# A change to a kernel

A Trainium2 kernel in raw Bass. Each change is traced through the code before it is run; then its result is given, and at the end why.

## The inputs

The reference program's inputs, by name, type and shape:

~~~text
x: float32 [50000, 128]
src: int32 [25000]
dst: int32 [25000]
edge_attr_32: float32 [25000, 32]
node_vec: float32 [50000]
L0_gnn_mW1: float32 [290, 128]
L0_gnn_mb1: float32 [128]
L0_gnn_mW2: float32 [128, 128]
L0_gnn_mb2: float32 [128]
L0_gnn_uW1: float32 [257, 128]
L0_gnn_ub1: float32 [128]
L0_gnn_uW2: float32 [128, 128]
L0_gnn_ub2: float32 [128]
L0_gnn_ln_gamma: float32 [128]
L0_gnn_ln_beta: float32 [128]
~~~

## The kernel

This version passes the check below. Parts that the changes do not touch are left out, as marked.

~~~python
from contextlib import ExitStack
import concourse.bass as bass
from concourse import mybir
P = 128
H = 128
EDGE_DIM = 32
NODES = 50000
EDGES = 25000
EPS = 1e-5
E_TILES = 4
E_STEP = E_TILES * P
EDGE_STEPS = -(-EDGES // E_STEP)
EDGES_PAD = EDGE_STEPS * E_STEP
N_TILES = 8
N_STEP = N_TILES * P
NODE_STEPS = -(-NODES // N_STEP)
NODES_PAD = NODE_STEPS * N_STEP
DUMMY = NODES_PAD
TABLE_ROWS = NODES_PAD + P
ROW = 1 + H
FEAT = 1 + EDGE_DIM + 1
SRC_ROW = 1 + EDGE_DIM + ROW
RING = 4
NEAR = 1024
SCATTER_LAG = 5
NODE_LAG = 7
ZERO_ROWS = 2048
ZERO_DMAS = NODES_PAD // ZERO_ROWS
CLEAR_ITS = 6
ZERO_REACH = 7
N_PARTS = 9 * N_TILES
PART_GROUPS = 1 + -(-NODE_STEPS // N_TILES)
ZERO_FIRST = 5
assert ZERO_REACH * N_STEP + NEAR <= ZERO_FIRST * ZERO_ROWS
MAGIC = 0x5F3759DF
NEWTON = 3
C_IDENT, C_LOWER, C_DUMMY, C_PLACE = 0, P, 2 * P, 2 * P + 1
EDGE_COLS = EDGES_PAD // P
C_COLS = C_PLACE + EDGE_COLS
WHOLE, EDGES_ONLY, NODES_ONLY = "whole", "edges", "nodes"
def wait(eng, semaphore, count):
    if isinstance(count, int) and count <= 0:
        return
    eng.wait_ge(semaphore, count)
def wait_apart(eng, semaphore, count, passed):
    if isinstance(count, int) and count <= 0:
        return
    eng.wait_ge(semaphore, count)
    eng.sem_inc(passed, 1)
class Step:
    def __init__(self, n, phase, quarter):
        self.n = n
        self.slot = phase % RING
        self.fills4 = quarter + phase // RING
        self.half = phase % 2
        self.fills2 = 2 * quarter + phase // 2
class Iteration:
    def __init__(self, mode, phase, quarter):
        self.mode = mode
        self.phase, self.quarter = phase, quarter
        self.n = RING * quarter + phase
        self.edges, self.nodes = mode != NODES_ONLY, mode != EDGES_ONLY
        self.lag = NODE_LAG if mode == WHOLE else 2
    def _step(self, shift, steps, present):
        n = self.n + shift
        if not present or (isinstance(n, int) and not 0 <= n < steps):
            return None
        return Step(n, self.phase + shift, self.quarter)
    def edge(self, shift):
        return self._step(shift, EDGE_STEPS, self.edges)
    def node(self, shift):
        return self._step(shift - self.lag, NODE_STEPS, self.nodes)
    def edges_upto(self, shift):
        if not self.edges:
            return EDGE_STEPS
        n = self.n + shift + 1
        return min(max(n, 0), EDGE_STEPS) if isinstance(n, int) else n
    def nodes_upto(self, shift):
        if not self.nodes:
            return 0
        n = self.n - self.lag + shift + 1
        return min(max(n, 0), NODE_STEPS) if isinstance(n, int) else n
    def stats_before(self):
        return self.n + (EDGE_STEPS if self.mode == NODES_ONLY else 0)
PIPELINES = {WHOLE: (NODE_LAG + 6, EDGE_STEPS - 2, NODE_STEPS + NODE_LAG + 4),
             EDGES_ONLY: (SCATTER_LAG + 4, EDGE_STEPS - 2, EDGE_STEPS + SCATTER_LAG),
             NODES_ONLY: (8, NODE_STEPS - 2, NODE_STEPS + 6)}
def run_pipeline(eng, mode, body):
    first, last, total = PIPELINES[mode]
    first = -(-first // RING)
    last = last // RING
    for n in range(first * RING):
        body(Iteration(mode, n % RING, n // RING))
    with eng.Fori(first, last) as quarter:
        for phase in range(RING):
            body(Iteration(mode, phase, quarter))
    for n in range(last * RING, total):
        body(Iteration(mode, n % RING, n // RING))
def gnn_layer(nc, rows, ends, dst_place, attr, node_vec, mW1, mb1, mW2, mb2, uW1, ub1, uW2, ub2,
              gamma, beta, consts, out):
    f32, bf16, i32 = mybir.dt.float32, mybir.dt.bfloat16, mybir.dt.int32
    ALU, ACT, AX = mybir.AluOpType, mybir.ActivationFunctionType, mybir.AxisListType
# ... lines 103 to 107 left out
    table = nc.dram_tensor("table", (TABLE_ROWS, H), f32, kind="Internal").ap()
    table_v = table[0:NODES_PAD, :].rearrange("(s p j) f -> s p (j f)", p=P, j=N_TILES)
    ctx = ExitStack()
    with ctx:
        def sb(name, shape, dt=f32):
            return ctx.enter_context(nc.sbuf_tensor(name, shape, dt))
        def pb(name, shape, dt=f32):
            return ctx.enter_context(nc.psum_tensor(name, shape, dt))
        def sem(name):
            return ctx.enter_context(nc.semaphore(name))
        const = sb("const_sb", [P, C_COLS])
        ident, lower = const[:, C_IDENT:C_IDENT + P], const[:, C_LOWER:C_LOWER + P]
        dummy_row, place = const[:, C_DUMMY:C_DUMMY + 1], const[:, C_PLACE:C_PLACE + EDGE_COLS]
        ident_b = sb("ident_b", [P, P], bf16)
        w_src, w_dst, w_feat = sb("w_src", [P, H]), sb("w_dst", [P, H]), sb("w_feat", [FEAT, H])
        w_node, w_agg, w_msg, w_msg_t = sb("w_node", [P, H]), sb("w_agg", [P, H]), sb("w_msg", [P, H]), sb("w_msg_t", [P, H])
        w_fold, w_out = sb("w_fold", [P, H]), sb("w_out", [P, H])
        mb1_col, ub1_col, mb2_col, w_coord_col = (sb(n, [P, 1]) for n in ("mb1_col", "ub1_col", "mb2_col", "w_coord_col"))
        gamma_b, beta_b = sb("gamma_b", [P, 1, H]), sb("beta_b", [P, 1, H])
        bias_rest = sb("bias_rest", [1, 2, 3, H])
        bias_part = sb("bias_part", [1, 2, 3, H], bf16)
        bias_rows = sb("bias_rows", [96, 2, H], bf16)
        ones_rows = sb("ones_rows", [96, P], bf16)
        coord = sb("coord", [P, NODE_STEPS, N_TILES])
        coord_rest = sb("coord_rest", [P, NODE_STEPS, N_TILES])
# ... lines 133 to 145 left out
        dst_in = [sb(f"dst_in{b}", [P, E_TILES, ROW]) for b in range(RING)]
        ends_norm = [sb(f"ends_norm{b}", [P, 2 * E_TILES, H]) for b in range(2)]
        ends_t, feat_t = sb("ends_t", [P, 2 * E_STEP]), sb("feat_t", [FEAT, E_STEP])
        hidden_e, msg, sums = sb("hidden_e", [P, E_STEP]), sb("msg", [P, E_STEP]), [sb(f"sums{b}", [P, E_TILES, H]) for b in range(RING)]
        equal = [sb(f"equal{b}", [P, E_TILES, P]) for b in range(RING)]
        upto, own_off = sb("upto", [P, E_TILES]), sb("own_off", [P, E_TILES])
        row_off = sb("row_off", [P, E_TILES])
        table_row = [sb(f"table_row{b}", [P, E_TILES], i32) for b in range(RING)]
        x_in = [sb(f"x_in{b}", [P, N_TILES, ROW]) for b in range(RING)]
        agg_in = [sb(f"agg_in{b}", [P, N_TILES, H]) for b in range(2)]
        x_norm = [sb(f"x_norm{b}", [P, N_TILES, H]) for b in range(2)]
        x_beta = [sb(f"x_beta{b}", [P, N_TILES, H]) for b in range(RING)]
        h_t, hidden_n = sb("h_t", [P, N_STEP]), sb("hidden_n", [P, N_STEP])
        y_norm = [sb(f"y_norm{b}", [P, N_TILES, H]) for b in range(2)]
        scaled = sb("scaled", [P, N_TILES, H])
        y_out = [sb(f"y_out{b}", [P, N_TILES, H]) for b in range(2)]
        NS = 3 * N_TILES
        stats = sb("stats", [P, NS, 6])
        s_add, s_sub, s_m2, s_m2s, s_sq, var = (
            sb(n, [P, NS]) for n in ("s_add", "s_sub", "s_m2", "s_m2s", "s_sq", "var"))
        guess = sb("guess", [P, NS], i32)
        root = [sb(f"root{n}", [P, NS]) for n in range(NEWTON)]
        root_a, root_b = sb("root_a", [P, NS]), sb("root_b", [P, NS])
        mean = [sb(f"mean{b}", [P, NS]) for b in range(RING)]
        rstd = [sb(f"rstd{b}", [P, NS]) for b in range(RING)]
        minus = [sb(f"minus{b}", [P, NS]) for b in range(RING)]
        ps_t = pb("ps_t", [P, N_STEP])
        ps_hid = pb("ps_hid", [P, N_STEP])
        ps_upd = pb("ps_upd", [P, N_STEP])
        ps_e = pb("ps_e", [P, E_STEP])
        ps_f = pb("ps_f", [P, E_STEP])
        sp_passed, pool_passed = sem("sp_passed"), sem("pool_passed")
        consts_loaded, weights_loaded = sem("consts_loaded"), sem("weights_loaded")
# ... lines 179 to 190 left out
        ends_transposed, ends_copied = sem("ends_transposed"), sem("ends_copied")
        hidden_e_summed, hidden_e_ready = sem("hidden_e_summed"), sem("hidden_e_ready")
        msg_summed, msg_ready = sem("msg_summed"), sem("msg_ready")
        equal_ready, rows_ready, row_ops = sem("equal_ready"), sem("rows_ready"), sem("row_ops")
        sums_summed, sums_ready = sem("sums_summed"), sem("sums_ready")
        scattered = sem("scattered")
        x_beta_ready, x_norm_ready = sem("x_beta_ready"), sem("x_norm_ready")
        x_transposed, x_copied = sem("x_transposed"), sem("x_copied")
        hidden_n_summed, hidden_n_ready = sem("hidden_n_summed"), sem("hidden_n_ready")
        update_summed, y_norm_ready = sem("update_summed"), sem("y_norm_ready")
# ... lines 201 to 203 left out
        def near_flag(eng):
            eng.wait_ge(near_known, 1)
            return eng.value_load(near[0:1, 0:1], min_val=0, max_val=1)
        N_WEIGHTS = 16
        @block.sync
        def _(sp):
# ... lines 210 to 227 left out
            def load_edges(s):
                b = s.slot
                wait_apart(sp, gathered[b], s.fills4 * 32 * E_TILES, sp_passed)
                wait_apart(sp, rows_ready, s.n - RING + 1, sp_passed)
                wait_apart(sp, ends_transposed, s.n - RING + 1, sp_passed)
                sp.dma_start(end_idx[b][:, :, :].rearrange("p t c -> p (t c)"), ends_v[s.n]).then_inc(edge_loaded[b], 16)
                sp.dma_start(dst_row[b][:, :], dst_v[bass.ds(s.n, 1), :].broadcast_to([P, E_STEP])).then_inc(edge_loaded[b], 16)
                sp.dma_start(src_in[b][:, :, 1:1 + EDGE_DIM], attr_v[s.n]).then_inc(edge_loaded[b], 16)
            def load_nodes(k):
                b = k.slot
                wait_apart(sp, x_norm_ready, k.n - RING + 1, sp_passed)
                wait_apart(sp, x_beta_ready, k.n - RING + 1, sp_passed)
                sp.dma_start(x_in[b][:, :, :].rearrange("p j f -> p (j f)"), rows_v[k.n]).then_inc(x_loaded[b], 16)
            def body(it):
                if isinstance(it.n, int) and it.n == 0:
                    for s in (it.edge(0), it.edge(1)):
                        if s:
                            load_edges(s)
                if s := it.edge(2):
                    load_edges(s)
                if isinstance(it.n, int) and it.n == 0:
                    for k in (it.node(0), it.node(1)):
                        if k:
                            load_nodes(k)
                if k := it.node(2):
                    load_nodes(k)
                if k := it.node(0):
                    b = k.half
                    reach = k.n + 2 if it.mode == WHOLE else EDGE_STEPS
                    wait_apart(sp, scattered, 16 * E_TILES * (min(reach, EDGE_STEPS) if isinstance(reach, int) else reach), sp_passed)
                    wait_apart(sp, hidden_n_summed, k.n - 1, sp_passed)
                    sp.dma_start(agg_in[b][:, :, :].rearrange("p j f -> p (j f)"), table_v[k.n]).then_inc(agg_loaded[b], 16)
                if k := it.node(-4):
                    b = k.half
                    wait_apart(sp, out_ready, k.n + 1, sp_passed)
                    sp.dma_start(out_v[k.n], y_out[b][:, :, :].rearrange("p j f -> p (j f)")).then_inc(stored[b], 16)
# ... lines 264 to 272 left out
        def _(pool):
            nc.gpsimd.memset(zeros[:, :], 0.0).then_inc(zeros_made, 1)
            def gather(s, t, side, dst):
                nc.gpsimd.indirect_dma_start(
                    out=dst, out_offset=None, in_=rows,
                    in_offset=bass.IndirectOffsetOnAxis(ap=end_idx[s.slot][:, t, side:side + 1], axis=0),
                ).then_inc(gathered[s.slot], 16)
            def body(it):
                new, old = it.edge(0), it.edge(-SCATTER_LAG)
                if new:
                    wait_apart(pool, edge_loaded[new.slot], (new.fills4 + 1) * 48, pool_passed)
                    wait_apart(pool, ends_norm_ready, new.n - RING + 1, pool_passed)
                    wait_apart(pool, ends_transposed, new.n - RING + 1, pool_passed)
                for t in range(E_TILES):
                    if new:
                        gather(new, t, 0, src_in[new.slot][:, t, 1 + EDGE_DIM:SRC_ROW])
                        gather(new, t, 1, dst_in[new.slot][:, t, :])
                    if old:
                        if t == 0:
                            wait_apart(pool, sums_ready, old.n + 1, pool_passed)
                            wait_apart(pool, rows_ready, old.n + 1, pool_passed)
                            if isinstance(old.n, int) and old.n == 0:
                                pool.wait_ge(zero_first, 16 * (ZERO_FIRST + 1))
                            if isinstance(old.n, int) and old.n == (ZERO_REACH if it.mode == WHOLE else 0):
                                pool.wait_ge(zero_rest, 16 * (ZERO_DMAS - ZERO_FIRST))
                        wait_apart(pool, scattered, 16 * (E_TILES * old.n + t), pool_passed)
                        nc.gpsimd.indirect_dma_start(
                            out=table, out_offset=bass.IndirectOffsetOnAxis(ap=table_row[old.slot][:, t:t + 1], axis=0),
                            in_=sums[old.slot][:, t, :], in_offset=None, compute_op=ALU.add,
                        ).then_inc(scattered, 16)
            flag = near_flag(pool)
            with pool.If(flag > 0):
                run_pipeline(pool, WHOLE, body)
            with pool.Else():
                run_pipeline(pool, EDGES_ONLY, body)
            pool.wait_ge(scattered, 16 * E_TILES * EDGE_STEPS)
        @block.tensor
        def _(pe):
            def cols(t):
                return slice(t * P, (t + 1) * P)
            pe.wait_ge(consts_loaded, 32)
            pe.wait_ge(off_most_ready, 1)
            nc.tensor.transpose(ps_f[0:1, 0:P], off_most[:, :], ident).then_inc(off_row_ready, 1)
            pe.wait_ge(weights_loaded, 16 * N_WEIGHTS)
            nc.tensor.transpose(ps_e[:, 0:P], w_msg[:, :], ident).then_inc(weights_multiplied, 1)
            pe.wait_ge(weights_copied, 1)
            nc.tensor.matmul(ps_hid[:, 0:P], w_msg_t[:, :], w_agg[:, :], start=True, stop=True)
            nc.tensor.matmul(ps_upd[0:1, 0:P], mb2_col[:, :], w_agg[:, :], start=True, stop=True).then_inc(weights_multiplied, 1)
            pe.wait_ge(parts_ready, 1)
            for g in range(PART_GROUPS):
                if g >= 2:
                    pe.wait_ge(parts_copied, g - 1)
                bank = (ps_t[0:N_PARTS, 0:E_STEP] if g % 2 == 0 else ps_t[0:N_PARTS, E_STEP:N_STEP]).bitcast(bf16)
                for j in range(N_TILES):
                    if g == 0:
                        last = nc.tensor.transpose(bank[:, cols(j)], wc_cols[:, j, :, :, :].rearrange("p j a w -> p (j a w)"), ident_b[:, :])
                    elif (k := (g - 1) * N_TILES + j) < NODE_STEPS:
                        last = nc.tensor.transpose(bank[:, cols(j)], coord_part[:, k, :, :, :].rearrange("p j a w -> p (j a w)"), ident_b[:, :])
                last.then_inc(parts_transposed, 1)
            pe.wait_ge(parts_copied, PART_GROUPS)
            pe.wait_ge(setup_ready, 1)
            pe.wait_ge(bias_spread, 1)
            def body(it):
                k, e, old = it.node(0), it.edge(-2), it.edge(-3)
                if k:
                    pe.wait_ge(x_norm_ready, k.n + 1)
                    wait(pe, x_copied, k.n)
                    wait(pe, ends_copied, it.edges_upto(-3))
                    for j in range(N_TILES):
                        last = nc.tensor.transpose(ps_t[:, cols(j)], x_norm[k.half][:, j, :], ident)
                    last.then_inc(x_transposed, 1)
                if old:
                    pe.wait_ge(hidden_e_ready, old.n + 1)
                    for t in range(E_TILES):
                        nc.tensor.matmul(ps_e[:, cols(t)], ones_rows[:, :], bias_rows[:, 0, :], start=True, stop=False)
                        last = nc.tensor.matmul(ps_e[:, cols(t)], hidden_e[:, cols(t)], w_fold[:, :], start=False, stop=True)
                    last.then_inc(msg_summed, 1)
                if e:
                    pe.wait_ge(ends_norm_ready, e.n + 1)
                    wait(pe, ends_copied, e.n)
                    wait(pe, x_copied, it.nodes_upto(0))
                    for t in range(2 * E_TILES):
                        nc.tensor.transpose(ps_t[:, cols(t)], ends_norm[e.half][:, t, :], ident)
                    pe.wait_ge(edge_loaded[e.slot], (e.fills4 + 1) * 48)
                    pe.wait_ge(gathered[e.slot], (e.fills4 + 1) * 32 * E_TILES)
                    pe.wait_ge(feat_joined, e.n + 1)
                    wait(pe, sums_ready, e.n - 1)
                    for t in range(E_TILES):
                        last = nc.tensor.transpose(ps_f[:, cols(t)], src_in[e.slot][:, t, 0:P], ident)
                    last.then_inc(ends_transposed, 1)
                if k:
                    pe.wait_ge(x_copied, k.n + 1)
                    wait(pe, hidden_n_ready, k.n)
                    pe.wait_ge(agg_loaded[k.half], 16 * (k.fills2 + 1))
                    for j in range(N_TILES):
                        if j % E_TILES == 0:
                            bank = slice(j * P, j * P + E_STEP)
                            nc.tensor.matmul(ps_hid[:, bank], w_node[:, :], h_t[:, bank], start=True, stop=False)
                        nc.tensor.matmul(ps_hid[:, cols(j)], wc_rows[:, j, :], coord_t[:, k.n, :], start=False, stop=False)
                        last = nc.tensor.matmul(ps_hid[:, cols(j)], agg_in[k.half][:, j, :], ident, is_transpose=True,
                                                start=False, stop=j % E_TILES == E_TILES - 1)
                    last.then_inc(hidden_n_summed, 1)
                if e:
                    pe.wait_ge(ends_copied, e.n + 1)
                    wait(pe, msg_ready, e.n)
                    nc.tensor.matmul(ps_e[:, :], w_src[:, :], ends_t[:, 0:E_STEP], start=True, stop=False)
                    nc.tensor.matmul(ps_e[:, :], w_dst[:, :], ends_t[:, E_STEP:], start=False, stop=False)
                    nc.tensor.matmul(ps_e[:, :], w_feat[:, :], feat_t[:, :], start=False, stop=True).then_inc(hidden_e_summed, 1)
                if old:
                    pe.wait_ge(msg_ready, old.n + 1)
                    pe.wait_ge(equal_ready, old.n + 1)
                    wait(pe, ends_copied, it.edges_upto(-2))
                    for t in range(E_TILES):
                        last = nc.tensor.matmul(ps_f[:, cols(t)], equal[old.slot][:, t, :], msg[:, cols(t)], start=True, stop=True)
                    last.then_inc(sums_summed, 1)
                if k:
                    pe.wait_ge(hidden_n_ready, k.n + 1)
                    wait(pe, y_norm_ready, k.n)
                    for j in range(N_TILES):
                        nc.tensor.matmul(ps_upd[:, cols(j)], ones_rows[:, :], bias_rows[:, 1, :], start=True, stop=False)
                        nc.tensor.matmul(ps_upd[:, cols(j)], hidden_n[:, cols(j)], w_out[:, :], start=False, stop=False)
                        last = nc.tensor.matmul(ps_upd[:, cols(j)], h_t[:, cols(j)], ident, is_transpose=True, start=False, stop=True)
                    last.then_inc(update_summed, 1)
            flag = near_flag(pe)
            with pe.If(flag > 0):
                run_pipeline(pe, WHOLE, body)
            with pe.Else():
                run_pipeline(pe, EDGES_ONLY, body)
                run_pipeline(pe, NODES_ONLY, body)
        @block.scalar
        def _(act):
            act.wait_ge(weights_multiplied, 1)
            nc.scalar.activation(w_msg_t[:, :], ps_e[:, 0:P], ACT.Copy).then_inc(weights_copied, 1)
            act.wait_ge(weights_multiplied, 2)
            nc.scalar.activation(w_fold[:, :], ps_hid[:, 0:P], ACT.Copy)
            nc.scalar.activation(bias_rest[0:1, 0, 0, :], ps_upd[0:1, 0:P], ACT.Copy).then_inc(weights_copied, 1)
            for g in range(PART_GROUPS):
                act.wait_ge(parts_transposed, g + 1)
                bank = (ps_t[0:N_PARTS, 0:E_STEP] if g % 2 == 0 else ps_t[0:N_PARTS, E_STEP:N_STEP]).bitcast(bf16)
                if g == 0:
                    dst, n = wc_rows[:, :, :], N_TILES
                else:
                    n = min(N_TILES, NODE_STEPS - (g - 1) * N_TILES)
                    dst = coord_t[:, (g - 1) * N_TILES:(g - 1) * N_TILES + n, :]
                nc.scalar.activation(dst.rearrange("q j p -> q (j p)"), bank[:, 0:n * P], ACT.Copy).then_inc(parts_copied, 1)
            act.wait_ge(setup_ready, 1)
            for w in range(3):
                last = nc.scalar.activation(bias_rows[32 * w:32 * w + 1, :, :], bias_part[0:1, :, w, :], ACT.Copy)
            last.then_inc(bias_spread, 1)
            def clear(first, rows_each, done):
                act.dma_start(table[first:first + P * rows_each, :].rearrange("(p r) f -> p (r f)", p=P),
                              zeros[:, 0:rows_each * H]).then_inc(done, 16)
            def body(it):
                if it.edges and isinstance(it.n, int) and it.n < CLEAR_ITS:
                    if it.n == 0:
                        act.wait_ge(zeros_made, 1)
                        tail = ZERO_DMAS * ZERO_ROWS
                        clear(tail, (TABLE_ROWS - tail) // P, zero_first)
                    for z in range(it.n * ZERO_DMAS // CLEAR_ITS, (it.n + 1) * ZERO_DMAS // CLEAR_ITS):
                        clear(z * ZERO_ROWS, ZERO_ROWS // P, zero_first if z < ZERO_FIRST else zero_rest)
                k, e, old, new, nxt, prev = it.node(0), it.edge(-2), it.edge(-3), it.edge(-1), it.node(1), it.node(-1)
                def norm_edges(tiles):
                    for c in tiles:
                        t = c % E_TILES
                        source = src_in[new.slot][:, t, FEAT:] if c < E_TILES else dst_in[new.slot][:, t, 1:]
                        last = nc.scalar.activation(ends_norm[new.half][:, c, :], source, ACT.Identity,
                                                    bias=minus[was][:, c:c + 1], scale=rstd[was][:, c:c + 1])
                    return last
                def norm_nodes(tiles):
                    for j in tiles:
                        c = 2 * E_TILES + j
                        last = nc.scalar.activation(x_norm[nxt.half][:, j, :], x_in[nxt.slot][:, j, 1:], ACT.Identity,
                                                    bias=minus[was][:, c:c + 1], scale=rstd[was][:, c:c + 1])
                    return last
                now, was = it.phase, (it.phase - 1) % RING
                if k:
                    act.wait_ge(x_transposed, k.n + 1)
                    wait(act, update_summed, k.n)
                    nc.scalar.activation(h_t[:, :], ps_t[:, :], ACT.Relu).then_inc(x_copied, 1)
                if new:
                    act.wait_ge(rstd_ready, it.stats_before())
                    act.wait_ge(gathered[new.slot], (new.fills4 + 1) * 32 * E_TILES)
                    wait(act, ends_transposed, new.n - 1)
                    norm_edges(range(E_TILES))
                if old:
                    act.wait_ge(msg_summed, old.n + 1)
                    wait(act, sums_summed, old.n)
                    nc.scalar.activation(msg[:, :], ps_e[:, :], ACT.Copy).then_inc(msg_ready, 1)
                if e:
                    act.wait_ge(ends_transposed, e.n + 1)
                    wait(act, hidden_e_summed, e.n)
                    nc.scalar.activation(ends_t[:, :], ps_t[:, :], ACT.Relu)
                    nc.scalar.activation(feat_t[:, :], ps_f[0:FEAT, :], ACT.Copy).then_inc(ends_copied, 1)
                if new:
                    norm_edges(range(E_TILES, 2 * E_TILES)).then_inc(ends_norm_ready, 1)
                if k:
                    act.wait_ge(hidden_n_summed, k.n + 1)
                    wait(act, update_summed, k.n)
                    nc.scalar.activation(hidden_n[:, :], ps_hid[:, :], ACT.Silu, bias=ub1_col[:, :]).then_inc(hidden_n_ready, 1)
                if nxt:
                    act.wait_ge(rstd_ready, it.stats_before())
                    act.wait_ge(x_loaded[nxt.slot], 16 * (nxt.fills4 + 1))
                    wait(act, x_transposed, nxt.n - 1)
                    norm_nodes(range(N_TILES // 2))
                if e:
                    act.wait_ge(hidden_e_summed, e.n + 1)
                    wait(act, msg_summed, e.n)
                    nc.scalar.activation(hidden_e[:, :], ps_e[:, :], ACT.Silu, bias=mb1_col[:, :]).then_inc(hidden_e_ready, 1)
                if old:
                    act.wait_ge(sums_summed, old.n + 1)
                    wait(act, scattered, 16 * E_TILES * (old.n - RING + 1))
                    nc.scalar.activation(sums[old.slot][:, :, :].rearrange("p t f -> p (t f)"), ps_f[:, :], ACT.Copy).then_inc(sums_ready, 1)
                if nxt:
                    norm_nodes(range(N_TILES // 2, N_TILES)).then_inc(x_norm_ready, 1)
                if prev:
                    act.wait_ge(rstd_ready, it.stats_before() + 1)
                    act.wait_ge(update_summed, prev.n + 1)
                    wait(act, scaled_ready, prev.n - 1)
                    for j in range(N_TILES):
                        c = 2 * E_TILES + N_TILES + j
                        last = nc.scalar.activation(y_norm[prev.half][:, j, :], ps_upd[:, j * P:(j + 1) * P], ACT.Identity,
                                                    bias=minus[now][:, c:c + 1], scale=rstd[now][:, c:c + 1])
                    last.then_inc(y_norm_ready, 1)
            flag = near_flag(act)
            with act.If(flag > 0):
                run_pipeline(act, WHOLE, body)
            with act.Else():
                run_pipeline(act, EDGES_ONLY, body)
                run_pipeline(act, NODES_ONLY, body)
        STAT_OPS = 15
        @block.vector
        def _(dve):
            V = nc.vector
            dve.wait_ge(consts_loaded, 32)
            V.tensor_tensor(off_place[:, :], dst_all[:, :], place, ALU.subtract).then_inc(setup_ops, 1)
# ... lines 508 to 510 left out
            V.tensor_reduce(off_most[:, :], off_square[:, :], AX.X, ALU.max).then_inc(off_most_ready, 1)
            V.tensor_copy(ident_b[:, :], ident)
            V.memset(bias_rows[:, :, :], 0.0)
            V.memset(ones_rows[:, :], 1.0)
            V.memset(wc_cols[:, :, :, :, :], 0.0).then_inc(setup_ops, 1)
            dve.wait_ge(off_row_ready, 1)
            V.tensor_reduce(off_max[:, :], ps_f[0:1, 0:P], AX.X, ALU.max).then_inc(setup_ops, 1)
            dve.wait_ge(setup_ops, 4)
            V.tensor_scalar(near[:, :], off_max[:, :], float(NEAR) ** 2, None, ALU.is_le).then_inc(near_known, 1)
            dve.wait_ge(weights_loaded, 16 * N_WEIGHTS)
            done = 4
            for part in range(3):
                c_from, w_from = (coord, w_coord_col[:, :]) if part == 0 else (coord_rest, wc_rest[:, part - 1:part])
                V.tensor_copy(wc_part[:, part:part + 1], w_from)
                V.tensor_copy(coord_part[:, :, :, part, :],
                              c_from[:, :, :].rearrange("p s (j o) -> p (s j) o", o=1).broadcast_to([P, NODE_STEPS * N_TILES, 3])
                              .rearrange("p (s j) w -> p s j w", j=N_TILES)).then_inc(setup_ops, 1)
                done += 1
                dve.wait_ge(setup_ops, done)
                if part < 2:
                    V.tensor_tensor(wc_rest[:, part:part + 1], w_from, wc_part[:, part:part + 1], ALU.subtract)
                    V.tensor_tensor(coord_rest[:, :, :], c_from[:, :, :], coord_part[:, :, :, part, 0], ALU.subtract).then_inc(setup_ops, 1)
                    done += 1
                    dve.wait_ge(setup_ops, done)
            for j in range(N_TILES):
                last = V.tensor_copy(wc_cols[:, j, j, :, :], wc_part[:, :].rearrange("p (o w) -> p o w", o=1).broadcast_to([P, 3, 3]))
            last.then_inc(parts_ready, 1)
            dve.wait_ge(weights_copied, 2)
            for part in range(3):
                V.tensor_copy(bias_part[:, :, part, :], bias_rest[:, :, part, :]).then_inc(setup_ops if part < 2 else setup_ready, 1)
                if part < 2:
                    done += 1
                    dve.wait_ge(setup_ops, done)
                    V.tensor_tensor(bias_rest[:, :, part + 1, :], bias_rest[:, :, part, :], bias_part[:, :, part, :],
                                    ALU.subtract).then_inc(setup_ops, 1)
                    done += 1
                    dve.wait_ge(setup_ops, done)
            def body(it):
                new, nxt, prev = it.edge(0), it.node(2), it.node(-1)
                own, done = it.edge(-1), it.node(-2)
                b = it.phase
                HALF = N_TILES // 2
                def beside(n):
                    if own and n < E_TILES:
                        if n == 0:
                            dve.wait_ge(edge_loaded[own.slot], (own.fills4 + 1) * 48)
                            wait(dve, sums_summed, own.n - RING + 1)
                        last = V.scalar_tensor_tensor(
                            equal[own.slot][:, n, :], dst_row[own.slot][:, :].rearrange("p (j t) -> p t j", t=E_TILES)[:, n, :],
                            end_idx[own.slot][:, n, 1:2], lower, ALU.is_equal, ALU.mult, accum_out=upto[:, n:n + 1])
                        if n == E_TILES - 1:
                            last.then_inc(equal_ready, 1)
                            V.tensor_scalar(own_off[:, :], end_idx[own.slot][:, :, 1], dummy_row, None, ALU.subtract).then_inc(row_ops, 1)
                    if own and n == E_TILES + 1:
                        dve.wait_ge(row_ops, 2 * own.n + 1)
                        V.scalar_tensor_tensor(row_off[:, :], upto[:, :], 1.5, own_off[:, :], ALU.is_lt, ALU.mult).then_inc(row_ops, 1)
                    if own and n == E_TILES + 3:
                        dve.wait_ge(row_ops, 2 * own.n + 2)
                        wait(dve, scattered, 16 * E_TILES * (own.n - RING + 1))
                        V.tensor_scalar(table_row[own.slot][:, :], row_off[:, :], dummy_row, None, ALU.add).then_inc(rows_ready, 1)
                    if done and n in (4, 6):
                        part = slice(0, HALF) if n == 4 else slice(HALF, N_TILES)
                        dve.wait_ge(y_norm_ready, done.n + 1)
                        last = V.tensor_tensor(scaled[:, part, :], y_norm[done.half][:, part, :],
                                               gamma_b[:, :, :].broadcast_to([P, HALF, H]), ALU.mult)
                        if n == 6:
                            last.then_inc(scaled_ready, 1)
                    if done and n in (8, 9):
                        part = slice(0, HALF) if n == 8 else slice(HALF, N_TILES)
                        dve.wait_ge(scaled_ready, done.n + 1)
                        dve.wait_ge(x_beta_ready, done.n + 1)
                        wait(dve, stored[done.half], 16 * done.fills2)
                        last = V.tensor_tensor(y_out[done.half][:, part, :], scaled[:, part, :], x_beta[done.slot][:, part, :], ALU.add)
                        if n == 9:
                            last.then_inc(out_ready, 1)
                    if nxt and n in (10, 11):
                        part = slice(0, HALF) if n == 10 else slice(HALF, N_TILES)
                        wait(dve, out_ready, nxt.n - RING + 1)
                        last = V.tensor_tensor(x_beta[nxt.slot][:, part, :], x_in[nxt.slot][:, part, 1:],
                                               beta_b[:, :, :].broadcast_to([P, HALF, H]), ALU.add)
                        if n == 11:
                            last.then_inc(x_beta_ready, 1)
                if not (new or nxt or prev):
                    for n in range(12):
                        beside(n)
                    return
                base = it.stats_before() * STAT_OPS
                lo = 0 if new else 2 * E_TILES if nxt else 2 * E_TILES + N_TILES
                hi = 2 * E_TILES + 2 * N_TILES if prev else 2 * E_TILES + N_TILES if nxt else 2 * E_TILES
                at = slice(lo, hi)
                if new:
                    dve.wait_ge(gathered[new.slot], (new.fills4 + 1) * 32 * E_TILES)
                    V.tensor_copy(src_in[new.slot][:, :, 0:1], dst_in[new.slot][:, :, 0:1]).then_inc(feat_joined, 1)
                    for t in range(E_TILES):
                        V.bn_stats(stats[:, t, :], src_in[new.slot][:, t, FEAT:])
                        last = V.bn_stats(stats[:, E_TILES + t, :], dst_in[new.slot][:, t, 1:])
                if nxt:
                    dve.wait_ge(x_loaded[nxt.slot], 16 * (nxt.fills4 + 1))
                    for j in range(N_TILES):
                        last = V.bn_stats(stats[:, 2 * E_TILES + j, :], x_in[nxt.slot][:, j, 1:])
                if prev:
                    dve.wait_ge(update_summed, prev.n + 1)
                    for j in range(N_TILES):
                        last = V.bn_stats(stats[:, 2 * E_TILES + N_TILES + j, :], ps_upd[:, j * P:(j + 1) * P])
                last.then_inc(stat_ops, 1)
                beside(0)
                dve.wait_ge(stat_ops, base + 1)
                V.tensor_tensor(s_add[:, at], stats[:, at, 1], stats[:, at, 4], ALU.add)
                V.tensor_tensor(s_sub[:, at], stats[:, at, 1], stats[:, at, 4], ALU.subtract)
                V.tensor_tensor(s_m2[:, at], stats[:, at, 2], stats[:, at, 5], ALU.add).then_inc(stat_ops, 1)
                beside(1)
                dve.wait_ge(stat_ops, base + 2)
                wait(dve, ends_norm_ready, it.edges_upto(-RING))
                wait(dve, x_norm_ready, it.nodes_upto(-2))
                V.scalar_tensor_tensor(s_sq[:, at], s_sub[:, at], 0.25, s_sub[:, at], ALU.mult, ALU.mult)
                V.tensor_scalar(mean[b][:, at], s_add[:, at], 0.5, None, ALU.mult)
                V.tensor_scalar(s_m2s[:, at], s_m2[:, at], 1.0 / H, EPS, ALU.mult, ALU.add).then_inc(stat_ops, 1)
                beside(2)
                dve.wait_ge(stat_ops, base + 3)
                V.tensor_tensor(var[:, at], s_m2s[:, at], s_sq[:, at], ALU.add).then_inc(stat_ops, 1)
                beside(3)
                dve.wait_ge(stat_ops, base + 4)
                V.tensor_scalar(guess[:, at], var[:, at].bitcast(i32), 1, None, ALU.logical_shift_right).then_inc(stat_ops, 1)
                beside(4)
                dve.wait_ge(stat_ops, base + 5)
                V.tensor_scalar(root[0][:, at].bitcast(i32), guess[:, at], -1, MAGIC, ALU.mult, ALU.add).then_inc(stat_ops, 1)
                op = 6
                for n in range(NEWTON):
                    result = root[n + 1] if n < NEWTON - 1 else rstd[b]
                    beside(5 + 2 * n)
                    dve.wait_ge(stat_ops, base + op)
                    V.tensor_tensor(root_a[:, at], root[n][:, at], root[n][:, at], ALU.mult).then_inc(stat_ops, 1)
                    beside(6 + 2 * n)
                    dve.wait_ge(stat_ops, base + op + 1)
                    V.scalar_tensor_tensor(root_b[:, at], root_a[:, at], -0.5, var[:, at], ALU.mult, ALU.mult).then_inc(stat_ops, 1)
# ... lines 646 to 658 left out
def kernel(x, src, dst, edge_attr_32, node_vec, L0_gnn_mW1, L0_gnn_mb1, L0_gnn_mW2, L0_gnn_mb2, L0_gnn_uW1,
# ... lines 660 to 687 left out
    args = [nc.dram_tensor(n, a.shape, mybir.dt.from_np(a.dtype), kind="ExternalInput").ap() for n, a in arrays.items()]
    out = nc.dram_tensor("out", (NODES_PAD, H), mybir.dt.float32, kind="ExternalOutput").ap()
# ... lines 690 to 693 left out
~~~

## The check

Each version is built for the chip and then run in the instruction-level simulator with its race detector on. The run must end, and the outputs must be finite and agree with the reference within bounds. A version can fail by a data race, a semaphore race, a deadlock, NaN or inf, wrong values, a read of memory that it has not written, or a refusal by the build. The simulator fills memory that was never written with NaN and refuses most reads of bytes that still belong to an earlier tile.

## Change 1, to the kernel above

~~~diff
--- before.py
+++ after.py
@@ -155,7 +155,8 @@
         agg_in = [sb(f"agg_in{b}", [P, N_TILES, H]) for b in range(2)]
         x_norm = [sb(f"x_norm{b}", [P, N_TILES, H]) for b in range(2)]
         x_beta = [sb(f"x_beta{b}", [P, N_TILES, H]) for b in range(RING)]
-        h_t, hidden_n = sb("h_t", [P, N_STEP]), sb("hidden_n", [P, N_STEP])
+        h_t = [sb(f"h_t{b}", [P, N_STEP]) for b in range(2)]
+        hidden_n = sb("hidden_n", [P, N_STEP])
         y_norm = [sb(f"y_norm{b}", [P, N_TILES, H]) for b in range(2)]
         scaled = sb("scaled", [P, N_TILES, H])
         y_out = [sb(f"y_out{b}", [P, N_TILES, H]) for b in range(2)]
@@ -333,7 +334,7 @@
             pe.wait_ge(setup_ready, 1)
             pe.wait_ge(bias_spread, 1)
             def body(it):
-                k, e, old = it.node(0), it.edge(-2), it.edge(-3)
+                k, prev, e, old = it.node(0), it.node(-1), it.edge(-2), it.edge(-3)
                 if k:
                     pe.wait_ge(x_norm_ready, k.n + 1)
                     wait(pe, x_copied, k.n)
@@ -341,6 +342,16 @@
                     for j in range(N_TILES):
                         last = nc.tensor.transpose(ps_t[:, cols(j)], x_norm[k.half][:, j, :], ident)
                     last.then_inc(x_transposed, 1)
+                if prev:
+                    pe.wait_ge(hidden_n_ready, prev.n + 1)
+                    for j in range(N_TILES):
+                        if j % E_TILES == 0:
+                            wait(pe, y_norm_ready, 2 * prev.n - 1 + j // E_TILES)
+                        nc.tensor.matmul(ps_upd[:, cols(j)], ones_rows[:, :], bias_rows[:, 1, :], start=True, stop=False)
+                        nc.tensor.matmul(ps_upd[:, cols(j)], hidden_n[:, cols(j)], w_out[:, :], start=False, stop=False)
+                        last = nc.tensor.matmul(ps_upd[:, cols(j)], h_t[prev.half][:, cols(j)], ident, is_transpose=True, start=False, stop=True)
+                        if j % E_TILES == E_TILES - 1:
+                            last.then_inc(update_summed, 1)
                 if old:
                     pe.wait_ge(hidden_e_ready, old.n + 1)
                     for t in range(E_TILES):
@@ -367,7 +378,7 @@
                     for j in range(N_TILES):
                         if j % E_TILES == 0:
                             bank = slice(j * P, j * P + E_STEP)
-                            nc.tensor.matmul(ps_hid[:, bank], w_node[:, :], h_t[:, bank], start=True, stop=False)
+                            nc.tensor.matmul(ps_hid[:, bank], w_node[:, :], h_t[k.half][:, bank], start=True, stop=False)
                         nc.tensor.matmul(ps_hid[:, cols(j)], wc_rows[:, j, :], coord_t[:, k.n, :], start=False, stop=False)
                         last = nc.tensor.matmul(ps_hid[:, cols(j)], agg_in[k.half][:, j, :], ident, is_transpose=True,
                                                 start=False, stop=j % E_TILES == E_TILES - 1)
@@ -385,14 +396,6 @@
                     for t in range(E_TILES):
                         last = nc.tensor.matmul(ps_f[:, cols(t)], equal[old.slot][:, t, :], msg[:, cols(t)], start=True, stop=True)
                     last.then_inc(sums_summed, 1)
-                if k:
-                    pe.wait_ge(hidden_n_ready, k.n + 1)
-                    wait(pe, y_norm_ready, k.n)
-                    for j in range(N_TILES):
-                        nc.tensor.matmul(ps_upd[:, cols(j)], ones_rows[:, :], bias_rows[:, 1, :], start=True, stop=False)
-                        nc.tensor.matmul(ps_upd[:, cols(j)], hidden_n[:, cols(j)], w_out[:, :], start=False, stop=False)
-                        last = nc.tensor.matmul(ps_upd[:, cols(j)], h_t[:, cols(j)], ident, is_transpose=True, start=False, stop=True)
-                    last.then_inc(update_summed, 1)
             flag = near_flag(pe)
             with pe.If(flag > 0):
                 run_pipeline(pe, WHOLE, body)
@@ -447,8 +450,8 @@
                 now, was = it.phase, (it.phase - 1) % RING
                 if k:
                     act.wait_ge(x_transposed, k.n + 1)
-                    wait(act, update_summed, k.n)
-                    nc.scalar.activation(h_t[:, :], ps_t[:, :], ACT.Relu).then_inc(x_copied, 1)
+                    wait(act, update_summed, 2 * k.n - 2)
+                    nc.scalar.activation(h_t[k.half][:, :], ps_t[:, :], ACT.Relu).then_inc(x_copied, 1)
                 if new:
                     act.wait_ge(rstd_ready, it.stats_before())
                     act.wait_ge(gathered[new.slot], (new.fills4 + 1) * 32 * E_TILES)
@@ -465,34 +468,35 @@
                     nc.scalar.activation(feat_t[:, :], ps_f[0:FEAT, :], ACT.Copy).then_inc(ends_copied, 1)
                 if new:
                     norm_edges(range(E_TILES, 2 * E_TILES)).then_inc(ends_norm_ready, 1)
-                if k:
-                    act.wait_ge(hidden_n_summed, k.n + 1)
-                    wait(act, update_summed, k.n)
-                    nc.scalar.activation(hidden_n[:, :], ps_hid[:, :], ACT.Silu, bias=ub1_col[:, :]).then_inc(hidden_n_ready, 1)
                 if nxt:
                     act.wait_ge(rstd_ready, it.stats_before())
                     act.wait_ge(x_loaded[nxt.slot], 16 * (nxt.fills4 + 1))
                     wait(act, x_transposed, nxt.n - 1)
                     norm_nodes(range(N_TILES // 2))
-                if e:
-                    act.wait_ge(hidden_e_summed, e.n + 1)
-                    wait(act, msg_summed, e.n)
-                    nc.scalar.activation(hidden_e[:, :], ps_e[:, :], ACT.Silu, bias=mb1_col[:, :]).then_inc(hidden_e_ready, 1)
-                if old:
-                    act.wait_ge(sums_summed, old.n + 1)
-                    wait(act, scattered, 16 * E_TILES * (old.n - RING + 1))
-                    nc.scalar.activation(sums[old.slot][:, :, :].rearrange("p t f -> p (t f)"), ps_f[:, :], ACT.Copy).then_inc(sums_ready, 1)
-                if nxt:
-                    norm_nodes(range(N_TILES // 2, N_TILES)).then_inc(x_norm_ready, 1)
+                if k:
+                    act.wait_ge(hidden_n_summed, k.n + 1)
+                    wait(act, update_summed, 2 * k.n)
+                    nc.scalar.activation(hidden_n[:, :], ps_hid[:, :], ACT.Silu, bias=ub1_col[:, :]).then_inc(hidden_n_ready, 1)
                 if prev:
                     act.wait_ge(rstd_ready, it.stats_before() + 1)
-                    act.wait_ge(update_summed, prev.n + 1)
+                    act.wait_ge(update_summed, 2 * prev.n + 2)
                     wait(act, scaled_ready, prev.n - 1)
                     for j in range(N_TILES):
                         c = 2 * E_TILES + N_TILES + j
                         last = nc.scalar.activation(y_norm[prev.half][:, j, :], ps_upd[:, j * P:(j + 1) * P], ACT.Identity,
                                                     bias=minus[now][:, c:c + 1], scale=rstd[now][:, c:c + 1])
-                    last.then_inc(y_norm_ready, 1)
+                        if j % E_TILES == E_TILES - 1:
+                            last.then_inc(y_norm_ready, 1)
+                if e:
+                    act.wait_ge(hidden_e_summed, e.n + 1)
+                    wait(act, msg_summed, e.n)
+                    nc.scalar.activation(hidden_e[:, :], ps_e[:, :], ACT.Silu, bias=mb1_col[:, :]).then_inc(hidden_e_ready, 1)
+                if nxt:
+                    norm_nodes(range(N_TILES // 2, N_TILES)).then_inc(x_norm_ready, 1)
+                if old:
+                    act.wait_ge(sums_summed, old.n + 1)
+                    wait(act, scattered, 16 * E_TILES * (old.n - RING + 1))
+                    nc.scalar.activation(sums[old.slot][:, :, :].rearrange("p t f -> p (t f)"), ps_f[:, :], ACT.Copy).then_inc(sums_ready, 1)
             flag = near_flag(act)
             with act.If(flag > 0):
                 run_pipeline(act, WHOLE, body)
@@ -568,12 +572,12 @@
                         dve.wait_ge(row_ops, 2 * own.n + 2)
                         wait(dve, scattered, 16 * E_TILES * (own.n - RING + 1))
                         V.tensor_scalar(table_row[own.slot][:, :], row_off[:, :], dummy_row, None, ALU.add).then_inc(rows_ready, 1)
-                    if done and n in (4, 6):
-                        part = slice(0, HALF) if n == 4 else slice(HALF, N_TILES)
-                        dve.wait_ge(y_norm_ready, done.n + 1)
+                    if done and n in (12, 13):
+                        part = slice(0, HALF) if n == 12 else slice(HALF, N_TILES)
+                        dve.wait_ge(y_norm_ready, 2 * done.n + 2)
                         last = V.tensor_tensor(scaled[:, part, :], y_norm[done.half][:, part, :],
                                                gamma_b[:, :, :].broadcast_to([P, HALF, H]), ALU.mult)
-                        if n == 6:
+                        if n == 13:
                             last.then_inc(scaled_ready, 1)
                     if done and n in (8, 9):
                         part = slice(0, HALF) if n == 8 else slice(HALF, N_TILES)
@@ -583,15 +587,15 @@
                         last = V.tensor_tensor(y_out[done.half][:, part, :], scaled[:, part, :], x_beta[done.slot][:, part, :], ALU.add)
                         if n == 9:
                             last.then_inc(out_ready, 1)
-                    if nxt and n in (10, 11):
-                        part = slice(0, HALF) if n == 10 else slice(HALF, N_TILES)
+                    if nxt and n in (14, 15):
+                        part = slice(0, HALF) if n == 14 else slice(HALF, N_TILES)
                         wait(dve, out_ready, nxt.n - RING + 1)
                         last = V.tensor_tensor(x_beta[nxt.slot][:, part, :], x_in[nxt.slot][:, part, 1:],
                                                beta_b[:, :, :].broadcast_to([P, HALF, H]), ALU.add)
-                        if n == 11:
+                        if n == 15:
                             last.then_inc(x_beta_ready, 1)
                 if not (new or nxt or prev):
-                    for n in range(12):
+                    for n in (12, 13, 14, 15, *range(12)):
                         beside(n)
                     return
                 base = it.stats_before() * STAT_OPS
@@ -608,9 +612,12 @@
                     dve.wait_ge(x_loaded[nxt.slot], 16 * (nxt.fills4 + 1))
                     for j in range(N_TILES):
                         last = V.bn_stats(stats[:, 2 * E_TILES + j, :], x_in[nxt.slot][:, j, 1:])
+                for n in (12, 13, 14, 15):
+                    beside(n)
                 if prev:
-                    dve.wait_ge(update_summed, prev.n + 1)
                     for j in range(N_TILES):
+                        if j % E_TILES == 0:
+                            dve.wait_ge(update_summed, 2 * prev.n + 1 + j // E_TILES)
                         last = V.bn_stats(stats[:, 2 * E_TILES + N_TILES + j, :], ps_upd[:, j * P:(j + 1) * P])
                 last.then_inc(stat_ops, 1)
                 beside(0)
~~~

### Trace

1. The diff, hunk by hunk.
   - SBUF: `h_t` becomes two buffers `[P, N_STEP]`; `hidden_n` stays single.
   - PE: `prev = it.node(-1)` is added. The `ps_upd` group moves from the end of `k` to the top of the next trip. It adds one to `update_summed` per half, and waits on `y_norm_ready` per half.
   - PE: the `ps_hid` matmul reads `h_t[k.half]`.
   - ACT: `h_t[k.half]` is written after `update_summed` reaches `2 * k.n - 2`. `hidden_n`, `y_norm`, `hidden_e`, `x_norm`'s second half and `sums` are reordered. `y_norm_ready` counts two per step.
   - DVE: `scaled` moves from n = 4, 6 to 12, 13, and `x_beta` from 10, 11 to 14, 15. Calls 12 to 15 run before the `prev` statistics. The tail list becomes `(12, 13, 14, 15, *range(12))`. `update_summed` is waited per half.

2. Space and operands of `h_t`. The second buffer adds 1024 x 4 = 4096 bytes per partition. The declarations are partly left out, so no total can be formed. The printed large ones (`x_in` 16512, `x_beta` 16384, `src_in` by its use 4 x 4 x 162 x 4 = 10368, and others of 8 KiB) come well below the roughly 208 KiB that the Trainium skill's SBUF page calls usable. Each new `h_t` operand is fp32 `[P, ...]` in SBUF, read by PE and written by ACT. `h_t[k.half]` is written by the Relu of the same step before either PE reader.

3. `h_t` reuse. Is `h_t[0]` overwritten at k = 2 while PE still reads step 0? ACT waits for `update_summed` >= 2*2 - 2 = 2, which is both halves of step 0. The `ps_hid` read of `h_t[0]` is earlier on PE, and that page says matmuls complete in program order. At k = 1 the count is 0 and the wait is skipped, since buffer 1 is fresh. Covered.

4. `hidden_n` reuse. At k = 1 ACT needs `update_summed` >= 2, and PE has issued update 0 at the top of that trip. PE's update for `prev` = 0 needs `hidden_n_ready` >= 1, from ACT's previous trip. No cycle arises between them.

5. `ps_upd`. It is 1024 fp32, two banks, and the halves j = 0..3 and 4..7 fall in different banks. For `prev.n` = 1 the waits are `y_norm_ready` >= 1 and >= 2, which are ACT's two halves of step 0. For `prev.n` = 0 they are -1 and 0, both skipped. DVE's reads for step 0 precede `rstd_ready`, on which ACT's `y_norm` waits, so they are also finished before PE writes again. Can DVE read one half while PE writes it? It waits for `update_summed` >= 2*prev.n + 1, then + 2, so each bank is read only after its own increment. The Trainium skill's PSUM rule about two engines in one bank and quadrant is respected.

6. ACT's new order. `y_norm` for `prev` now precedes `hidden_e` and `sums`. It needs `rstd_ready` of the current trip, so DVE must get through that trip's statistics first. The edge waits there reach back: `sums_summed` to `own.n - 3`, `scattered` to `own.n - 3`. With trip N, `own.n` = N - 1, so these concern edge steps up to N - 5, whose `sums` ACT wrote in trip N - 2. That leaves DVE's own waits to examine.

7. DVE calls 12 and 13. They wait for `y_norm_ready` >= 2 * done.n + 2, and `done` is `prev` of the preceding trip, whose `y_norm` ACT issues after that trip's `rstd_ready`. So this is met. The write of `scaled` follows the preceding trip's calls 8 and 9, which read it, with `stat_ops` waits after them.

8. DVE calls 14 and 15. The lines are `wait(dve, out_ready, nxt.n - RING + 1)` before writing `x_beta[nxt.slot]`, and `if n == 9: last.then_inc(out_ready, 1)` for `done`. Which step's `out_ready` does the wait need?
   - `nxt = it.node(2)` and `done = it.node(-2)`, so `done.n = nxt.n - 4`.
   - `out_ready` reaches `done.n + 1` = `nxt.n - 3` when call 9 of `done` completes.
   - The wait's count is `nxt.n - 4 + 1` = `nxt.n - 3`.
   The count needed is therefore exactly the one supplied by call 9 of this very trip.

9. Order of calls within the trip. Before the change, n = 10 came after n = 9, so the increment stood ahead of the wait. After it, `for n in (12, 13, 14, 15): beside(n)` runs before the `prev` statistics, before `beside(0)` and hence before the calls 8 and 9 inside the Newton loop: n = 1 calls `beside(5 + 2 * n)` = 7 and `beside(6 + 2 * n)` = 8, and n = 2 calls 9.

10. Run it in WHOLE mode, lag 7, trips 0 to 15 unrolled.
    - Trip N = 5: `nxt.n` = 0, count -3, skipped. Trips 6 and 7 give `nxt.n` = 1, 2, skipped.
    - Trip 8: `nxt.n` = 3, count 0, skipped; `done` is None.
    - Trip 9: `nxt.n` = 4, count 1; `k.n` = 2, `prev.n` = 1, `done.n` = 0. `out_ready` is still 0, because step 0's call 9 comes later in trip 9.
    DVE stops at `out_ready >= 1`, and the only printed increment of `out_ready` lies behind that wait on DVE itself. SP only waits on it.

11. Can another engine free it? No printed line elsewhere raises `out_ready`. The vector queue is strict FIFO by the Trainium skill, so the later add cannot pass the wait. With lag 2, NODES_ONLY meets the same at its trip 4. Other engines then stall: ACT on `rstd_ready`, PE behind `y_norm_ready` and `hidden_n_ready`.

12. Tail list. `(12, 13, 14, 15, *range(12))` runs only without `nxt`, so 14 and 15 do nothing there, and 12, 13 precede 8, 9. That path holds, but is never reached.

13. Weighing. No race or unwritten read was found in the steps before trip 9: the per-half counts, the two `h_t` buffers and the bank split all close. The self-wait in step 10 holds on every schedule and in both modes. The forecast is a hang on the vector engine in the trip with `nxt.n` = 4, waiting for `out_ready` that its own later instruction would raise.

Verdict before the run: it deadlocks (chance of passing: 3 in 100).

### Result

The version deadlocked.

~~~text
DeadlockException: Deadlock detected!
simulate(): machine quiescent with 15 timeline(s) still parked — deadlock:
  Core 0: DVE waits for an instruction of its own.
  The program has branches, so an instruction said to be still to come may never run.
  Core 0: DVE is stuck at I-11638 (TensorTensor, kernel.py:593): out_ready (Sem157) is 0 and must be >= 1. DVE I-11696 (TensorTensor, kernel.py:587) would ad
~~~

## Trying a fix

Step 10 names the fault: line 593 is call 14's `x_beta` add, awaiting `out_ready` >= 1 at 0; line 587, I-11696, is call 9's later increment (message cut at "would ad"). `x_beta` must follow call 9; restoring calls 10 and 11 keeps the early `scaled`.

~~~diff
--- before.py
+++ after.py
@@ -588,13 +588,13 @@
                         if n == 9:
                             last.then_inc(out_ready, 1)
-                    if nxt and n in (14, 15):
-                        part = slice(0, HALF) if n == 14 else slice(HALF, N_TILES)
+                    if nxt and n in (10, 11):
+                        part = slice(0, HALF) if n == 10 else slice(HALF, N_TILES)
                         wait(dve, out_ready, nxt.n - RING + 1)
                         last = V.tensor_tensor(x_beta[nxt.slot][:, part, :], x_in[nxt.slot][:, part, 1:],
                                                beta_b[:, :, :].broadcast_to([P, HALF, H]), ALU.add)
-                        if n == 15:
+                        if n == 11:
                             last.then_inc(x_beta_ready, 1)
                 if not (new or nxt or prev):
-                    for n in (12, 13, 14, 15, *range(12)):
+                    for n in (12, 13, *range(12)):
                         beside(n)
                     return
@@ -613,5 +613,5 @@
                     for j in range(N_TILES):
                         last = V.bn_stats(stats[:, 2 * E_TILES + j, :], x_in[nxt.slot][:, j, 1:])
-                for n in (12, 13, 14, 15):
+                for n in (12, 13):
                     beside(n)
                 if prev:
~~~

Call 9 now raises `out_ready` before call 10 waits for that count, and `x_beta` is again written only after its slot's old step is read. Call 10 is printed in the Newton loop; call 11 likely stands in the left-out lines, which the change does not touch. No space or count is added. The remaining risk is a second fault in the per-half counts or ACT's new order, which the hang hid; recounting their waits showed no cycle. Chance of passing: 88 in 100.

The patched version passed the check.

The run confirms that with `x_beta` behind call 9 the wait is met and the program ends, in the simulator only, as the patched version was not run on a chip. The patch cures the fault and gives up one part of the change, `x_beta` ahead of the `prev` statistics. The forecast guessed that call 11 stands in left-out lines; the pass bears that out, as `x_beta_ready` rises only there.

## Why change 1 failed

The code's own order decides the case: an increment that an engine must supply for its own wait has to be issued ahead of that wait. Before the change, calls 8 and 9 preceded 10 and 11, whose wait on `out_ready` keeps the shared `x_beta` slot until `y_out` has read it. By the strict first-in-first-out vector queue that step 11 names, a chip would hang too; it was not run on a chip.

The trace in hindsight. The forecast was right, and by the right cause. Steps 8 to 10 decided it, and recounted, these hold.

Step 12 is false in "is never reached": in EDGES_ONLY the branch without `new`, `nxt` and `prev` runs from trip 49, before NODES_ONLY starts, although with `done` None. That the vector engine runs these pipelines in this order is likely, as its own calls are left out.

Step 11 is false about PE. ACT stops in trip 9 at `y_norm`, ahead of `norm_nodes(range(N_TILES // 2, N_TILES))`, so `x_norm_ready` stays at 3, and PE stops in trip 10 at `pe.wait_ge(x_norm_ready, k.n + 1)` with `k.n` = 3, before it comes to `hidden_n_ready` or `y_norm_ready`.

In step 3 "that page" points to the SBUF page; the order of matmuls stands on the PSUM page.

Step 2 rested on left-out declarations; the simulated run settles that the build had space. The patched version, which keeps the two `h_t` buffers, the per-half counts and the early `scaled`, passed with them together, in the simulator only. No second fault showed.

To carry over. When calls within one engine's program are reordered, compute which trip supplies each semaphore count waited on, and where that same engine makes the increment, confirm it is still issued ahead of the wait.
